# A change to a kernel

A Trainium2 kernel in Tile. Each change is traced through the code before it is run; then its result is given, and at the end why.

## The inputs

From the reference program:

~~~python
kernel_name = 'mk_gnn_resnorm_d1_gnn_r8_3e2c7a'
_drawn_inputs = setup_inputs
def setup_inputs(seed: int=0):
    np.random.seed(seed)
    _w = jnp.asarray
    def _rec_inputs():
        import jax
        import jax.numpy as jnp
        _gk = jax.random.key(seed)
        x = -0.000202 + 1 * jax.random.normal(jax.random.fold_in(_gk, 1), (12500, 128), jnp.float32)
        _s = jax.random.randint(jax.random.fold_in(_gk, 2), (200000,), 0, 12500, jnp.int32)
        _d = jax.random.randint(jax.random.fold_in(_gk, 3), (200000,), 0, 12500, jnp.int32)
        _loop = jnp.arange(12500, dtype=jnp.int32)
        src = jnp.concatenate([_s, _d, _loop])
        dst = jnp.concatenate([_d, _s, _loop])
        _o = jnp.argsort(dst, stable=True)
        src = src[_o]
        dst = dst[_o]
        return (x, src, dst)
    x, src, dst = _rec_inputs()
    def _L0_gnn_setup():
        import jax, jax.numpy as jnp
        import numpy as np
        N_NODES = 6250
        N_EDGES = 100000
        DIM = 128
        ATTN_DIM = 64
        key = jax.random.key(seed)
        ks = jax.random.split(key, 8)
        X = jax.random.normal(ks[0], (N_NODES, DIM), dtype=jnp.float32)
        edge_index = jax.random.randint(ks[1], (2, N_EDGES), 0, N_NODES, dtype=jnp.int64)
        s = 1.0 / np.sqrt(DIM)
        sa = 1.0 / np.sqrt(ATTN_DIM)
        Wq = jax.random.uniform(ks[2], (DIM, ATTN_DIM), jnp.float32, -s, s)
        Wk = jax.random.uniform(ks[3], (DIM, ATTN_DIM), jnp.float32, -s, s)
        Wphi = jax.random.uniform(ks[4], (ATTN_DIM,), jnp.float32, -sa, sa)
        Wy_w = jax.random.uniform(ks[5], (DIM, DIM), jnp.float32, -s, s)
        Wy_b = jax.random.uniform(ks[6], (DIM,), jnp.float32, -s, s)
        We = jax.random.uniform(ks[7], (ATTN_DIM, DIM), jnp.float32, -sa, sa)
        return {'X': X, 'edge_index': edge_index, 'Wq': Wq, 'Wk': Wk, 'Wphi': Wphi, 'Wy_w': Wy_w, 'Wy_b': Wy_b, 'We': We}
    _L0_gnn_all = _L0_gnn_setup()
    _L0_gnn_in = {k: v for k, v in _L0_gnn_all.items() if k in ('Wq', 'Wk', 'Wphi', 'Wy_w', 'Wy_b', 'We')}
    del _L0_gnn_all
    return {'x': x, 'src': src, 'dst': dst, 'L0_gnn_Wq': _L0_gnn_in['Wq'], 'L0_gnn_Wk': _L0_gnn_in['Wk'], 'L0_gnn_Wphi': _L0_gnn_in['Wphi'], 'L0_gnn_Wy_w': _L0_gnn_in['Wy_w'], 'L0_gnn_Wy_b': _L0_gnn_in['Wy_b'], 'L0_gnn_We': _L0_gnn_in['We']}
def setup_inputs(seed=0):
    import zlib
    import numpy as np
    out = dict(_drawn_inputs(seed))
    spreads = {}
    factors = {}
    for name, (base, spread) in spreads.items():
        noise = np.random.default_rng([zlib.crc32(name.encode()), seed]).standard_normal(out[name].shape)
        drawn = base * np.exp(spread * noise) if base else spread * noise
        out[name] = jnp.asarray(drawn.astype(out[name].dtype))
    for name, factor in factors.items():
        out[name] = (out[name] * factor).astype(out[name].dtype)
    return out
~~~

## The kernel

This version passes the check below.

~~~python
from contextlib import ExitStack
import concourse.bass as bass
import concourse.tile as tile
from concourse import bass_isa, mybir
from concourse.masks import make_identity
from concourse._compat import with_exitstack
F32 = mybir.dt.float32
I32 = mybir.dt.int32
AF = mybir.ActivationFunctionType
ALU = mybir.AluOpType
AX = mybir.AxisListType
PSUM = bass.MemoryType.PSUM
DRAM = bass.MemoryType.DRAM
P = 128
N_ACC = 2
GROUP = 6
BODY = 48
CHUNK = 7
EPS = 1e-5
@with_exitstack
def kernel_body(
    ctx: ExitStack,
    tc: tile.TileContext,
    x: bass.AP,
    src: bass.AP,
    dst: bass.AP,
    wq: bass.AP,
    wk: bass.AP,
    wphi: bass.AP,
    wy: bass.AP,
    wyb: bass.AP,
    we: bass.AP,
    out: bass.AP,
):
    nc = tc.nc
    N, D = x.shape
    A = wq.shape[1]
    E = src.shape[0]
    R = D + 1 + A
    NB = -(-N // P)
    NFULL = N // P
    LAST = N - NFULL * P
    NPAD = NB * P
    NROWS = NPAD + P
    NCHUNK = NB // CHUNK
    assert NB % CHUNK == 0 and NFULL == NB - 1
    const = ctx.enter_context(tc.tile_pool(name="const", bufs=1))
    dram = ctx.enter_context(tc.tile_pool(name="dram", bufs=1, space=DRAM))
    kv_tab = dram.tile([NPAD, R], F32, name="kv_tab")
    q_tab = dram.tile([NPAD, A], F32, name="q_tab")
    accs = [dram.tile([NROWS, R], F32, name=f"acc{i}") for i in range(N_ACC)]
    xs = const.tile([P, NB, D], F32, name="xs")
    nc.vector.memset(xs[:, NFULL, :], 0.0)
    for c in range(NCHUNK):
        b0, b1 = c * CHUNK, min((c + 1) * CHUNK, NFULL)
        nc.sync.dma_start(
            out=xs[:, b0:b1, :], in_=x[b0 * P : b1 * P, :].rearrange("(c p) d -> p c d", p=P)
        )
    nc.sync.dma_start(out=xs[:LAST, NFULL, :], in_=x[NFULL * P : N, :])
    wall = const.tile([P, D + 2 * A], F32, name="wall")
    nc.scalar.dma_start(out=wall[:, 0:D], in_=wy)
    nc.scalar.dma_start(out=wall[:, D : D + A], in_=wk)
    nc.scalar.dma_start(out=wall[:, D + A : D + 2 * A], in_=wq)
    bias = const.tile([P, D], F32, name="bias")
    nc.scalar.dma_start(out=bias, in_=wyb.partition_broadcast(P))
    phi = const.tile([P, A], F32, name="phi")
    nc.scalar.dma_start(out=phi, in_=wphi.partition_broadcast(P))
    we_sb = const.tile([A, D], F32, name="we_sb")
    nc.scalar.dma_start(out=we_sb, in_=we)
    ident = const.tile([P, P], F32, name="ident")
    make_identity(nc, ident)
    before = const.tile([P, P], F32, name="before")
    nc.gpsimd.memset(before, 1.0)
    nc.gpsimd.affine_select(
        out=before, in_=before, compare_op=ALU.is_gt, fill=0.0, base=0,
        pattern=[[-1, P]], channel_multiplier=1,
    )
    spare = const.tile([P, 1], F32, name="spare")
    nc.gpsimd.iota(
        spare, pattern=[[0, 1]], base=NPAD, channel_multiplier=1,
        allow_small_or_imprecise_dtypes=True,
    )
    eps = const.tile([P, 1], F32, name="eps")
    nc.vector.memset(eps, EPS)
    nshift = const.tile([P, 1], F32, name="nshift")
    nc.vector.tensor_reduce(nshift, phi, AX.X, ALU.add, apply_absolute_value=True)
    nc.vector.tensor_scalar(nshift, nshift, -64.0, 0.0, op0=ALU.add, op1=ALU.max)
    nc.vector.tensor_scalar_mul(nshift, nshift, -1.0)
    smax = const.tile([P, 1], F32, name="smax")
    nc.vector.memset(smax, -3.0e38)
    per = NROWS * R // P
    part = per // 9
    assert per * P == NROWS * R and part * 9 == per
    with tc.tile_pool(name="zero", bufs=1) as zp:
        zero = zp.tile([P, part], F32, name="zero")
        nc.gpsimd.memset(zero, 0.0)
        for acc in accs:
            flat = acc.rearrange("n r -> (n r)").rearrange("(p f) -> p f", p=P)
            for i in range(9):
                nc.scalar.dma_start(out=flat[:, i * part : (i + 1) * part], in_=zero)
        with tc.tile_pool(name="prj", bufs=2) as pp, tc.tile_pool(
            name="prj_t", bufs=3
        ) as tp, tc.tile_pool(name="prj_ps", bufs=3, space=PSUM) as ps:
            for c in range(NCHUNK):
                kvs = pp.tile([P, CHUNK, R], F32, name="kvs")
                qs = pp.tile([P, CHUNK, A], F32, name="qs")
                nc.gpsimd.memset(kvs[:, :, D : D + 1], 1.0)
                for j in range(CHUNK):
                    pt = ps.tile([P, P], F32, name="pt")
                    nc.tensor.transpose(pt, xs[:, c * CHUNK + j, :], ident)
                    xt = tp.tile([P, P], F32, name="xt")
                    nc.vector.tensor_copy(xt, pt)
                    po = ps.tile([P, D + 2 * A], F32, name="po")
                    nc.tensor.matmul(po, lhsT=xt, rhs=wall, start=True, stop=True)
                    nc.vector.tensor_tensor(kvs[:, j, 0:D], po[:, 0:D], bias, ALU.add)
                    nc.scalar.copy(kvs[:, j, D + 1 : R], po[:, D : D + A])
                    nc.scalar.copy(qs[:, j, :], po[:, D + A : D + 2 * A])
                rows = slice(c * CHUNK * P, (c + 1) * CHUNK * P)
                nc.sync.dma_start(
                    out=kv_tab[rows, :].rearrange("(c p) r -> p c r", p=P), in_=kvs
                )
                nc.sync.dma_start(
                    out=q_tab[rows, :].rearrange("(c p) a -> p c a", p=P), in_=qs
                )
    with tc.tile_pool(name="idx", bufs=2) as ip, tc.tile_pool(
        name="rows", bufs=4
    ) as rp, tc.tile_pool(name="wrk", bufs=3) as wp, tc.tile_pool(
        name="sel_ps", bufs=3, space=PSUM
    ) as sps, tc.tile_pool(name="sum_ps", bufs=3, space=PSUM) as ups:
        def edges(first, nt, n):
            ld = "(p t) -> p t"
            isrc = ip.tile([P, BODY], I32, name="isrc")
            idst = ip.tile([P, BODY], I32, name="idst")
            nc.sync.dma_start(
                out=isrc[:n, :nt], in_=src[bass.ds(first, n * nt)].rearrange(ld, p=n)
            )
            nc.sync.dma_start(
                out=idst[:n, :nt], in_=dst[bass.ds(first, n * nt)].rearrange(ld, p=n)
            )
            fsrc = ip.tile([P, BODY], F32, name="fsrc")
            nc.vector.tensor_copy(fsrc[:n, :nt], isrc[:n, :nt])
            scores = ip.tile([P, BODY], F32, name="scores")
            groups = [(g, min(GROUP, nt - g)) for g in range(0, nt, GROUP)]
            def gather(g, m):
                kv = rp.tile([P, GROUP, R], F32, name="kv")
                q = rp.tile([P, GROUP, A], F32, name="q")
                for j in range(m):
                    t = g + j
                    nc.gpsimd.indirect_dma_start(
                        out=kv[:n, j, :], out_offset=None, in_=kv_tab,
                        in_offset=bass.IndirectOffsetOnAxis(ap=idst[:n, t : t + 1], axis=0),
                    )
                    nc.gpsimd.indirect_dma_start(
                        out=q[:n, j, :], out_offset=None, in_=q_tab,
                        in_offset=bass.IndirectOffsetOnAxis(ap=isrc[:n, t : t + 1], axis=0),
                    )
                return kv, q
            def compute(g, m, kv, q):
                sels = []
                for j0 in range(0, m, 2):
                    srow = sps.tile([P, 2, P], F32, name="srow")
                    for j in range(j0, min(j0 + 2, m)):
                        nc.tensor.transpose(
                            srow[:n, j - j0, :n],
                            fsrc[:n, g + j : g + j + 1].to_broadcast([n, n]),
                            ident[:n, :n],
                        )
                    sels.append(srow)
                seen = wp.tile([P, GROUP], F32, name="seen")
                for j in range(m):
                    scr = wp.tile([P, P], F32, name="scr")
                    nc.vector.scalar_tensor_tensor(
                        scr[:n, :n], sels[j // 2][:n, j % 2, :n], fsrc[:n, g + j : g + j + 1],
                        before[:n, :n], op0=ALU.is_equal, op1=ALU.mult,
                        accum_out=seen[:n, j : j + 1],
                    )
                off = wp.tile([P, GROUP], F32, name="off")
                nc.vector.tensor_scalar(
                    off[:n, :m], fsrc[:n, g : g + m], spare[:n, 0:1], -1.0,
                    op0=ALU.subtract, op1=ALU.mult,
                )
                mov = wp.tile([P, GROUP], F32, name="mov")
                nc.vector.scalar_tensor_tensor(
                    mov[:n, :m], seen[:n, :m], 0.5, off[:n, :m], op0=ALU.is_gt, op1=ALU.mult
                )
                to = wp.tile([P, GROUP], I32, name="to")
                nc.vector.tensor_tensor(to[:n, :m], mov[:n, :m], fsrc[:n, g : g + m], ALU.add)
                e = kv[:n, :m, D + 1 : R]
                nc.vector.tensor_tensor(e, e, q[:n, :m, :], ALU.add)
                nc.scalar.activation(e, e, AF.Tanh)
                we_ = wp.tile([P, GROUP, A], F32, name="we_")
                nc.vector.tensor_tensor(
                    we_[:n, :m, :], e, phi[:n].unsqueeze(1).to_broadcast([n, m, A]), ALU.mult
                )
                nc.vector.tensor_reduce(scores[:n, g : g + m], we_[:n, :m, :], AX.X, ALU.add)
                w = wp.tile([P, GROUP], F32, name="w")
                nc.scalar.activation(
                    w[:n, :m], scores[:n, g : g + m], AF.Exp, bias=nshift[:n, 0:1]
                )
                for j0 in range(0, m, 2):
                    k = min(2, m - j0)
                    pu = ups.tile([P, 2, R], F32, name="pu")
                    for j in range(j0, j0 + k):
                        sel = wp.tile([P, P], F32, name="sel")
                        nc.vector.tensor_scalar(
                            sel[:n, :n], sels[j // 2][:n, j % 2, :n],
                            fsrc[:n, g + j : g + j + 1], w[:n, j : j + 1],
                            op0=ALU.is_equal, op1=ALU.mult,
                        )
                        nc.tensor.matmul(
                            pu[:n, j - j0, :], lhsT=sel[:n, :n], rhs=kv[:n, j, :],
                            start=True, stop=True,
                        )
                    su = wp.tile([P, 2, R], F32, name="su", bufs=6)
                    nc.scalar.copy(su[:n, :k, :], pu[:n, :k, :])
                    for j in range(j0, j0 + k):
                        nc.gpsimd.indirect_dma_start(
                            out=accs[(g + j) % N_ACC],
                            out_offset=bass.IndirectOffsetOnAxis(
                                ap=to[:n, j : j + 1], axis=0
                            ),
                            in_=su[:n, j - j0, :], in_offset=None, compute_op=ALU.add,
                        )
            ahead = [gather(*groups[0])]
            for i, (g, m) in enumerate(groups):
                if i + 1 < len(groups):
                    ahead.append(gather(*groups[i + 1]))
                compute(g, m, *ahead.pop(0))
            most = wp.tile([P, 1], F32, name="most")
            nc.vector.tensor_reduce(most[:n], scores[:n, :nt], AX.X, ALU.max)
            nc.vector.tensor_tensor(smax[:n], smax[:n], most[:n], ALU.max)
        full = E // P
        loops = full // BODY
        with tc.For_i(0, loops * BODY * P, BODY * P) as i:
            edges(i, BODY, P)
        done = loops * BODY * P
        if full % BODY:
            edges(done, full % BODY, P)
            done += (full % BODY) * P
        if done < E:
            edges(done, 1, E - done)
    floor = const.tile([P, 1], F32, name="floor")
    nc.gpsimd.partition_all_reduce(floor, smax, P, bass_isa.ReduceOp.max)
    nc.scalar.activation(floor, floor, AF.Exp, bias=nshift[:, 0:1])
    nc.vector.tensor_scalar_mul(floor, floor, 1e-9)
    with tc.tile_pool(name="fin", bufs=2) as fp, tc.tile_pool(
        name="fin_t", bufs=3
    ) as tp, tc.tile_pool(name="fin_ps", bufs=3, space=PSUM) as ps:
        for c in range(NCHUNK):
            rows = slice(c * CHUNK * P, (c + 1) * CHUNK * P)
            parts = []
            for a, acc in enumerate(accs):
                s = fp.tile([P, CHUNK, R], F32, name=f"s{a}")
                (nc.sync if a % 2 else nc.scalar).dma_start(
                    out=s, in_=acc[rows, :].rearrange("(c p) r -> p c r", p=P)
                )
                parts.append(s)
            s = parts[0]
            for more in parts[1:]:
                nc.gpsimd.tensor_add(s, s, more)
            rden = fp.tile([P, CHUNK], F32, name="rden")
            nc.vector.tensor_scalar(rden, s[:, :, D], floor[:, 0:1], None, op0=ALU.add)
            nc.vector.reciprocal(rden, rden)
            y = fp.tile([P, CHUNK, D], F32, name="y")
            mv = fp.tile([P, CHUNK, 2], F32, name="mv")
            for j in range(CHUNK):
                pt = ps.tile([A, P], F32, name="pt")
                nc.tensor.transpose(pt, s[:, j, D + 1 : R], ident)
                et = tp.tile([A, P], F32, name="et")
                nc.scalar.copy(et, pt)
                po = ps.tile([P, D], F32, name="po")
                nc.tensor.matmul(po, lhsT=et, rhs=we_sb, start=True, stop=True)
                nc.vector.tensor_tensor(y[:, j, :], po, s[:, j, 0:D], ALU.add)
                nc.vector.scalar_tensor_tensor(
                    y[:, j, :], y[:, j, :], rden[:, j : j + 1], xs[:, c * CHUNK + j, :],
                    op0=ALU.mult, op1=ALU.add,
                )
                st = tp.tile([P, 6], F32, name="st")
                nc.vector.bn_stats(st, y[:, j, :])
                nc.vector.bn_aggr(mv[:, j, :], st)
            rstd = fp.tile([P, CHUNK], F32, name="rstd")
            nc.scalar.activation(rstd, mv[:, :, 1], AF.Sqrt, bias=eps[:, 0:1])
            nc.vector.reciprocal(rstd, rstd)
            for j in range(CHUNK):
                nc.vector.tensor_scalar(
                    y[:, j, :], y[:, j, :], mv[:, j, 0:1], rstd[:, j : j + 1],
                    op0=ALU.subtract, op1=ALU.mult,
                )
            b0, b1 = c * CHUNK, min((c + 1) * CHUNK, NFULL)
            nc.sync.dma_start(
                out=out[b0 * P : b1 * P, :].rearrange("(c p) d -> p c d", p=P),
                in_=y[:, : b1 - b0, :],
            )
            if b1 < (c + 1) * CHUNK:
                nc.sync.dma_start(out=out[NFULL * P : N, :], in_=y[:LAST, CHUNK - 1, :])
_INS = ['x', 'src', 'dst', 'L0_gnn_Wq', 'L0_gnn_Wk', 'L0_gnn_Wphi', 'L0_gnn_Wy_w', 'L0_gnn_Wy_b', 'L0_gnn_We']
_OUTS = [((12500, 128), 'float32')]
def kernel(**inputs):
    import numpy as _np
    import concourse.bacc as _bacc
    import concourse.tile as _tile
    from concourse import mybir as _mybir
    from concourse.bass_utils import run_bass_kernel_spmd as _run
    nc = _bacc.Bacc("TRN2", target_bir_lowering=False, num_devices=1)
    arrays, args = {}, []
    for name in _INS:
        a = _np.ascontiguousarray(inputs[name])
        arrays[f"in_{name}_dram"] = a
        args.append(nc.dram_tensor(f"in_{name}_dram", a.shape, _mybir.dt.from_np(a.dtype), kind="ExternalInput").ap())
    for i, (shape, dtype) in enumerate(_OUTS):
        dt = _mybir.dt.from_np(_np.dtype(dtype))
        args.append(nc.dram_tensor(f"out_{i}_dram", shape, dt, kind="ExternalOutput").ap())
    with _tile.TileContext(nc) as tc:
        kernel_body(tc, *args)
    r = _run(nc, [arrays], core_ids=[0])
    got = tuple(r.results[0][f"out_{i}_dram"] for i in range(len(_OUTS)))
    return got[0]
~~~

## The check

Each version is built for the chip and then run in the instruction-level simulator with its race detector on. The run must end, and the outputs must be finite and agree with the reference within bounds. A version can fail by a data race, a semaphore race, a deadlock, NaN or inf, wrong values, a read of memory that it has not written, or a refusal by the build. The simulator fills memory that was never written with NaN and refuses most reads of bytes that still belong to an earlier tile. Tile gives a tile its slot at its first write; tiles of one tag take their slots in the order in which the code first writes them, while other ready work may be reordered; a deadlock over slots is found when the kernel is built.

## Change 1, to the kernel above

~~~diff
--- before.py
+++ after.py
@@ -5,6 +5,7 @@
 from concourse.masks import make_identity
 from concourse._compat import with_exitstack
 F32 = mybir.dt.float32
+BF16 = mybir.dt.bfloat16
 I32 = mybir.dt.int32
 AF = mybir.ActivationFunctionType
 ALU = mybir.AluOpType
@@ -12,26 +13,671 @@
 PSUM = bass.MemoryType.PSUM
 DRAM = bass.MemoryType.DRAM
 P = 128
+EPS = 1e-5
+G = 4
+DEEP = 12
+SOON = 8
+NCB = 14
+ENDS = (8, 4, 2)
+PAD = float.fromhex("0x1.fffffep+0")
+FAR = 256.0
+KEY0 = 1 << 29
+SPLIT = (
+    ((0, 128),),
+    ((32, 64), (64, 128), (0, 32)),
+    ((64, 128), (0, 64)),
+    ((96, 128), (0, 96)),
+)
 N_ACC = 2
 GROUP = 6
 BODY = 48
 CHUNK = 7
-EPS = 1e-5
+def gnn_resnorm(tc, x, src, dst, wq, wk, wphi, wy, wyb, we, out):
+    nc = tc.nc
+    with tc.tile_pool(name="flag", bufs=1) as fp:
+        flag = fp.tile([1, 1], I32, name="flag")
+        one_pass(tc, x, src, dst, wq, wk, wphi, wy, wyb, we, out, flag)
+        bad = nc.values_load(flag, min_val=0, max_val=1)
+        with tc.If(bad > 0):
+            general(tc, x, src, dst, wq, wk, wphi, wy, wyb, we, out)
+def symmetry(nc, pool, mps, src, dst, ident, iota, row, bad):
+    E = src.shape[0]
+    C = 1
+    while C * P < E + 1:
+        C *= 2
+    LC = C.bit_length() - 1
+    LP = 7
+    n = E // P
+    rem = E - n * P
+    W = n + 1 if rem else n
+    ka = pool.tile([P, C], F32, name="ka")
+    kb = pool.tile([P, C], F32, name="kb")
+    for t, s in ((ka, src), (kb, dst)):
+        i = t.bitcast(I32)
+        if rem:
+            nc.vector.memset(i[:, n : n + 1], 0)
+            nc.scalar.dma_start(out=i[:rem, n : n + 1], in_=s[n * P : E].unsqueeze(1))
+        nc.scalar.dma_start(out=i[:, :n], in_=s[0 : n * P].rearrange("(p f) -> p f", p=P))
+    yield
+    CH = 1024
+    tmp = [pool.tile([P, CH], F32, name=f"tmp{i}") for i in range(3)]
+    for c in range(0, W, CH):
+        m = min(CH, W - c)
+        s, d = ka.bitcast(I32)[:, c : c + m], kb.bitcast(I32)[:, c : c + m]
+        lo, hi = tmp[0].bitcast(I32)[:, :m], tmp[1].bitcast(I32)[:, :m]
+        eq = tmp[2][:, :m]
+        nc.vector.tensor_tensor(lo, s, d, ALU.min)
+        yield
+        nc.vector.tensor_tensor(hi, s, d, ALU.max)
+        yield
+        nc.vector.tensor_tensor(eq, s, d, ALU.is_equal)
+        yield
+        nc.vector.tensor_tensor(s, s, d, ALU.is_lt)
+        yield
+        nc.vector.tensor_scalar(lo, lo, 15, KEY0, op0=ALU.logical_shift_left, op1=ALU.bitwise_or)
+        yield
+        nc.vector.tensor_single_scalar(hi, hi, 1, op=ALU.logical_shift_left)
+        yield
+        nc.vector.tensor_tensor(lo, lo, hi, ALU.bitwise_or)
+        yield
+        nc.vector.tensor_tensor(lo, lo, s, ALU.bitwise_or)
+        yield
+        nc.vector.scalar_tensor_tensor(
+            ka[:, c : c + m], eq, PAD, tmp[0][:, :m], op0=ALU.mult, op1=ALU.max
+        )
+        yield
+    nc.vector.memset(ka[:, W:], PAD)
+    rowi = pool.tile([P, 1], I32, name="rowi")
+    nc.vector.tensor_copy(rowi, row)
+    biti = pool.tile([P, LP], I32, name="biti")
+    for b in range(LP):
+        nc.vector.tensor_scalar(
+            biti[:, b : b + 1], rowi, b, 1, op0=ALU.logical_shift_right, op1=ALU.bitwise_and
+        )
+    sgn = pool.tile([P, LP], F32, name="sgn")
+    nc.vector.tensor_scalar(sgn, biti, -2.0, 1.0, op0=ALU.mult, op1=ALU.add)
+    turn = pool.tile([P, LP + 1], F32, name="turn")
+    nc.vector.tensor_copy(turn[:, 0:1], sgn[:, 0:1])
+    nc.vector.tensor_copy(turn[:, LP : LP + 1], sgn[:, LP - 1 : LP])
+    nc.vector.tensor_tensor(turn[:, 1:LP], sgn[:, 0 : LP - 1], sgn[:, 1:LP], ALU.mult)
+    yield
+    cur, nxt = ka, kb
+    def halves(d):
+        nonlocal cur, nxt
+        i = cur.rearrange("p (c s d) -> p c s d", s=2, d=d)
+        o = nxt.rearrange("p (c s d) -> p c s d", s=2, d=d)
+        for s, op in enumerate((ALU.min, ALU.max)):
+            nc.vector.tensor_tensor(o[:, :, s, :], i[:, :, 0, :], i[:, :, 1, :], op)
+            yield
+        cur, nxt = nxt, cur
+    def both_ways(d, k):
+        nonlocal cur, nxt
+        pat = "p (b w c s d) -> p b w c s d"
+        i = cur.rearrange(pat, w=2, s=2, d=d, c=2**k // (2 * d))
+        o = nxt.rearrange(pat, w=2, s=2, d=d, c=2**k // (2 * d))
+        for w in range(2):
+            for s in range(2):
+                op = ALU.max if s != w else ALU.min
+                nc.vector.tensor_tensor(
+                    o[:, :, w, :, s, :], i[:, :, w, :, 0, :], i[:, :, w, :, 1, :], op
+                )
+                if s:
+                    yield
+        cur, nxt = nxt, cur
+    def transposed():
+        nonlocal cur, nxt
+        for c in range(0, C, 4 * P):
+            pt = mps.tile([P, 512], F32, name="mps")
+            for j in range(4):
+                nc.tensor.transpose(
+                    pt[:, j * P : (j + 1) * P], cur[:, c + j * P : c + (j + 1) * P], ident
+                )
+            nc.scalar.copy(nxt[:, c : c + 4 * P], pt)
+            yield
+        cur, nxt = nxt, cur
+    for k in range(1, LC):
+        for j in reversed(range(k)):
+            yield from both_ways(2**j, k)
+    for k in range(LC, LC + LP + 1):
+        for c in range(0, C, C // 2):
+            v = cur[:, c : c + C // 2]
+            nc.scalar.activation(v, v, AF.Copy, scale=turn[:, k - LC : k - LC + 1])
+            yield
+        if k > LC:
+            yield from transposed()
+            for j in reversed(range(k - LC)):
+                yield from halves(2**j)
+            yield from transposed()
+        for j in reversed(range(LC)):
+            yield from halves(2**j)
+    ki = cur.bitcast(I32)
+    nk = C // CH
+    follow = pool.tile([P, 1], I32, name="follow")
+    nc.sync.dma_start(out=follow[0 : P - 1, :], in_=ki[1:P, 0:1])
+    nc.sync.dma_start(out=follow[P - 1 : P, :], in_=ki[P - 1 : P, C - 1 : C])
+    up = pool.tile([P, nk], F32, name="up")
+    for c in range(nk):
+        t = tmp[0].bitcast(I32)
+        nc.vector.tensor_single_scalar(t, ki[:, c * CH : (c + 1) * CH], 1, op=ALU.bitwise_and)
+        yield
+        nc.vector.tensor_reduce(up[:, c : c + 1], t, AX.X, ALU.add)
+        yield
+    tot = pool.tile([P, 1], F32, name="tot")
+    nc.vector.tensor_reduce(tot, up, AX.X, ALU.add)
+    nc.vector.tensor_scalar(tot, tot, 2.0, -float(C), op0=ALU.mult, op1=ALU.add)
+    lower = pool.tile([P, P], F32, name="lower")
+    nc.vector.tensor_scalar(lower, iota, row[:, 0:1], None, op0=ALU.is_gt)
+    pt = mps.tile([P, 512], F32, name="mps")
+    nc.tensor.matmul(pt[:, 0:1], lhsT=lower, rhs=tot, start=True, stop=True)
+    run = pool.tile([P, nk + 1], F32, name="run")
+    nc.vector.tensor_copy(run[:, 0:1], pt[:, 0:1])
+    yield
+    off = pool.tile([P, nk], F32, name="off")
+    for c in range(nk):
+        a = c * CH
+        di, d1, s = tmp[0].bitcast(I32), tmp[1], tmp[2]
+        nc.vector.tensor_single_scalar(di, ki[:, a : a + CH], 1, op=ALU.bitwise_and)
+        yield
+        nc.vector.tensor_scalar(d1, di, -1.0, None, op0=ALU.add)
+        yield
+        nc.vector.tensor_tensor_scan(
+            s, di, d1, run[:, c : c + 1], op0=ALU.add, op1=ALU.add
+        )
+        yield
+        nc.vector.tensor_copy(run[:, c + 1 : c + 2], s[:, CH - 1 : CH])
+        m = CH if c < nk - 1 else CH - 1
+        nc.vector.tensor_tensor(
+            di[:, :m], ki[:, a : a + m], ki[:, a + 1 : a + 1 + m], ALU.bitwise_xor
+        )
+        if m < CH:
+            nc.vector.tensor_tensor(di[:, m:], ki[:, C - 1 : C], follow, ALU.bitwise_xor)
+        yield
+        nc.vector.scalar_tensor_tensor(d1, di, 1.5, s, op0=ALU.is_gt, op1=ALU.mult)
+        yield
+        nc.vector.tensor_reduce(
+            off[:, c : c + 1], d1, AX.X, ALU.max, apply_absolute_value=True
+        )
+        yield
+    nc.vector.tensor_reduce(bad, off, AX.X, ALU.max)
+    yield
 @with_exitstack
-def kernel_body(
-    ctx: ExitStack,
-    tc: tile.TileContext,
-    x: bass.AP,
-    src: bass.AP,
-    dst: bass.AP,
-    wq: bass.AP,
-    wk: bass.AP,
-    wphi: bass.AP,
-    wy: bass.AP,
-    wyb: bass.AP,
-    we: bass.AP,
-    out: bass.AP,
-):
+def one_pass(ctx, tc, x, src, dst, wq, wk, wphi, wy, wyb, we, out, flag):
+    nc = tc.nc
+    N, D = x.shape
+    A = wq.shape[1]
+    E = src.shape[0]
+    R = D + A + 1
+    PITCH = 256
+    NB = -(-N // P)
+    NFULL = N // P
+    LAST = N - NFULL * P
+    NT = -(-E // P)
+    NTB = -(-NT // P)
+    reme = E - (NT - 1) * P
+    def window(t):
+        c = (P * t + P // 2) * N / E
+        return max(0, min((NB * P - P) // 32, round((c - P // 2) / 32)))
+    win = [window(t) for t in range(NT)]
+    groups = [(t, min(G, NT - t)) for t in range(0, NT, G)]
+    NG = len(groups)
+    NCH = NB // NCB
+    assert NB == NCH * NCB == (NCH - 1) * NCB + sum(ENDS) and NFULL == NB - 1
+    norms = {c * NCB + NCB: c * NCB for c in range(NCH - 1)}
+    b = (NCH - 1) * NCB
+    for m in ENDS:
+        norms[b + m] = b
+        b += m
+    const = ctx.enter_context(tc.tile_pool(name="const", bufs=1))
+    idxp = ctx.enter_context(tc.tile_pool(name="idxp", bufs=3))
+    xp = ctx.enter_context(tc.tile_pool(name="xp", bufs=3))
+    nump = ctx.enter_context(tc.tile_pool(name="nump", bufs=2))
+    wk1 = ctx.enter_context(tc.tile_pool(name="wk1", bufs=2))
+    wk2 = ctx.enter_context(tc.tile_pool(name="wk2", bufs=3))
+    qwp = ctx.enter_context(tc.tile_pool(name="qwp", bufs=8))
+    qp = ctx.enter_context(tc.tile_pool(name="qp", bufs=8))
+    accp = ctx.enter_context(tc.tile_pool(name="accp", bufs=6))
+    bps = ctx.enter_context(tc.tile_pool(name="bps", bufs=1, space=PSUM))
+    xps = ctx.enter_context(tc.tile_pool(name="xps", bufs=1, space=PSUM))
+    qps = ctx.enter_context(tc.tile_pool(name="qps", bufs=1, space=PSUM))
+    dps = ctx.enter_context(tc.tile_pool(name="dps", bufs=2, space=PSUM))
+    aps = ctx.enter_context(tc.tile_pool(name="aps", bufs=2, space=PSUM))
+    mps = ctx.enter_context(tc.tile_pool(name="mps", bufs=1, space=PSUM))
+    idx_rows = {}
+    def load_idx(b):
+        if b >= NTB:
+            return
+        r = []
+        n = min(P, E // P - b * P)
+        for s, name, pad in ((src, "srow", 0), (dst, "drow", N - 1)):
+            t = idxp.tile([P, P], I32, name=name)
+            if n < P:
+                nc.vector.memset(t, pad)
+            nc.sync.dma_start(
+                out=t[:n, :], in_=s[b * P * P : (b * P + n) * P].rearrange("(t p) -> t p", p=P)
+            )
+            if n < P and reme < P:
+                nc.sync.dma_start(out=t[n : n + 1, :reme], in_=s[E - reme : E].unsqueeze(0))
+            r.append(t)
+        idx_rows[b] = r
+    xs = {}
+    def load_x(c):
+        if c >= NCH:
+            return
+        b0, b1 = c * NCB, c * NCB + NCB
+        xs[c] = xp.tile([P, NCB, D], F32, name="xs")
+        parts = [(b0, b1)] if c else [(0, 2), (2, b1)]
+        for p0, p1 in parts:
+            p2 = min(p1, NFULL)
+            if p1 > NFULL:
+                nc.vector.memset(xs[c][:, NFULL - b0, :], 0.0)
+            nc.sync.dma_start(
+                out=xs[c][:, p0 - b0 : p2 - b0, :],
+                in_=x[p0 * P : p2 * P, :].rearrange("(c p) d -> p c d", p=P),
+            )
+            if p1 > NFULL:
+                nc.sync.dma_start(out=xs[c][:LAST, NFULL - b0, :], in_=x[NFULL * P : N, :])
+    load_idx(0)
+    wins = const.tile([P, 2 * A + D], F32, name="wins")
+    nc.scalar.dma_start(out=wins[:, 0:A], in_=wk)
+    nc.scalar.dma_start(out=wins[:, A : 2 * A], in_=wq)
+    phi = const.tile([P, A + 1], F32, name="phi")
+    nc.scalar.dma_start(out=phi[:, 0:A], in_=wphi.partition_broadcast(P))
+    nc.scalar.dma_start(out=wins[:, 2 * A :], in_=wy)
+    web = const.tile([A + 1, D], F32, name="web")
+    nc.scalar.dma_start(out=web[0:A, :], in_=we)
+    nc.scalar.dma_start(out=web[A : A + 1, :], in_=wyb.unsqueeze(0))
+    load_x(0)
+    load_idx(1)
+    load_x(1)
+    ident = const.tile([P, P], F32, name="ident")
+    make_identity(nc, ident)
+    identb = const.tile([P, P], BF16, name="identb")
+    nc.vector.tensor_copy(identb, ident)
+    iota = const.tile([P, P], F32, name="iota")
+    nc.gpsimd.iota(iota, pattern=[[1, P]], base=0, channel_multiplier=0,
+                   allow_small_or_imprecise_dtypes=True)
+    row = const.tile([P, 1], F32, name="row")
+    nc.gpsimd.iota(row, pattern=[[0, 1]], base=0, channel_multiplier=1,
+                   allow_small_or_imprecise_dtypes=True)
+    other = const.tile([P, P], BF16, name="other")
+    nc.vector.tensor_scalar(other, ident, FAR, -FAR, op0=ALU.mult, op1=ALU.add)
+    eps = const.tile([P, 1], F32, name="eps")
+    nc.vector.memset(eps, EPS)
+    ones = const.tile([1, P], F32, name="ones")
+    nc.vector.memset(ones, 1.0)
+    wk_s, wq_s, wy_s = wins[:, 0:A], wins[:, A : 2 * A], wins[:, 2 * A :]
+    shift = phi[:, A : A + 1]
+    nc.vector.tensor_reduce(shift, phi[:, 0:A], AX.X, ALU.add, apply_absolute_value=True)
+    nc.vector.tensor_scalar(shift, shift, -64.0, 0.0, op0=ALU.add, op1=ALU.max)
+    nc.vector.tensor_scalar_mul(shift, shift, -1.0)
+    mean = const.tile([P, 2], F32, name="mean")
+    nc.vector.tensor_reduce(mean[:, 0:1], wy_s, AX.X, ALU.add)
+    nc.vector.tensor_reduce(mean[: A + 1, 1:2], web, AX.X, ALU.add)
+    nc.vector.tensor_scalar_mul(mean[:, 0:1], mean[:, 0:1], 1.0 / D)
+    nc.vector.tensor_scalar_mul(mean[: A + 1, 1:2], mean[: A + 1, 1:2], 1.0 / D)
+    wy_c = const.tile([P, D], F32, name="wy_c")
+    nc.vector.tensor_scalar(wy_c, wy_s, mean[:, 0:1], None, op0=ALU.subtract)
+    web_c = const.tile([A + 1, D], F32, name="web_c")
+    nc.vector.tensor_scalar(web_c, web, mean[: A + 1, 1:2], None, op0=ALU.subtract)
+    scores = const.tile([P, NTB * P], F32, name="scores")
+    den = const.tile([P, NB], F32, name="den")
+    dfl = const.tile([P, NB], F32, name="dfl")
+    smax = const.tile([P, 1], F32, name="smax")
+    nc.vector.memset(smax, -3.0e38)
+    least = const.tile([P, NTB], F32, name="least")
+    most = const.tile([P, NTB], F32, name="most")
+    base = const.tile([P, NTB], F32, name="base")
+    for t in (least, most, base):
+        nc.vector.memset(t, 0.0)
+    uneven = const.tile([P, 1], F32, name="uneven")
+    bufs = [const.tile([P, G, PITCH], F32, name=f"xe{i}") for i in range(DEEP)]
+    for b in bufs:
+        nc.vector.memset(b[:, :, R - 1 : R], 1.0)
+    ctx.enter_context(tc.manual_schedule())
+    idx = {}
+    def prep_idx(b):
+        rs, rd = idx_rows.pop(b)
+        n = min(P, NT - b * P)
+        f = idxp.tile([P, P], F32, name="rowf")
+        nc.vector.tensor_copy(f, rs)
+        pt = mps.tile([P, 512], F32, name="mps")
+        nc.tensor.transpose(pt[:, 0:P], f, ident)
+        isrc = idxp.tile([P, P], I32, name="isrc")
+        nc.vector.tensor_copy(isrc, pt[:, 0:P])
+        yield
+        da = idxp.tile([P, P], I32, name="da")
+        nc.vector.tensor_single_scalar(da, rd, P - 1, op=ALU.bitwise_and)
+        dm = idxp.tile([P, P], BF16, name="dm")
+        nc.vector.tensor_copy(dm, da)
+        idx[b] = (isrc, dm)
+        idx.pop(b - 3, None)
+        load_idx(b + 1)
+        yield
+        brow = idxp.tile([1, P], F32, name="brow")
+        t = b * P
+        while t < b * P + n:
+            t1 = t
+            while t1 < b * P + n and win[t1] == win[t]:
+                t1 += 1
+            nc.vector.memset(brow[:, t - b * P : t1 - b * P], 32.0 * win[t])
+            t = t1
+        yield
+        pt = mps.tile([P, 512], F32, name="mps")
+        nc.tensor.matmul(pt[:n, 0:1], lhsT=brow[:, :n], rhs=ones[:, 0:1], start=True, stop=True)
+        nc.vector.tensor_copy(base[:n, b : b + 1], pt[:n, 0:1])
+        nc.vector.tensor_reduce(least[:n, b : b + 1], rd[:n, :], AX.X, ALU.min)
+        nc.vector.tensor_reduce(most[:n, b : b + 1], rd[:n, :], AX.X, ALU.max)
+    qs = {}
+    def prep_q(b):
+        c, j = divmod(b, NCB)
+        if c and not j:
+            load_x(c + 1)
+        xb = xs[c][:, j, :]
+        pt = mps.tile([P, 512], F32, name="mps")
+        nc.tensor.transpose(pt[:, 0:P], xb, ident)
+        xt = wk2.tile([P, P], F32, name="xt0")
+        nc.scalar.copy(xt, pt[:, 0:P])
+        sx = wk2.tile([P, 1], F32, name="sx")
+        scr = wk2.tile([P, D], F32, name="scr")
+        nc.scalar.activation(scr, xb, AF.Copy, scale=-1.0 / D, accum_out=sx)
+        nc.scalar.activation(xb, xb, AF.Identity, bias=sx[:, 0:1])
+        yield
+        pq = mps.tile([P, 512], F32, name="mps")
+        nc.tensor.matmul(pq[:, 0:A], lhsT=xt, rhs=wq_s, start=True, stop=True)
+        qs[b] = qp.tile([P, 3, A], BF16, name="qs")
+        qs.pop(b - 8, None)
+        q = wk2.tile([P, A], F32, name="q")
+        nc.scalar.copy(q, pq[:, 0:A])
+        yield
+        for i in range(3):
+            nc.vector.tensor_copy(qs[b][:, i, :], q)
+            if i < 2:
+                nc.vector.tensor_tensor(q, q, qs[b][:, i, :], ALU.subtract)
+        yield
+    qws = {}
+    def prep_w(w):
+        b, r = divmod(w, 4)
+        qw = qwp.tile([P, 3, A], BF16, name="qw")
+        nc.sync.dma_start(out=qw[32 * r : P], in_=qs[b][32 * r : P])
+        if r:
+            nc.sync.dma_start(out=qw[0 : 32 * r], in_=qs[b + 1][0 : 32 * r])
+        qws[w] = qw
+    st = {}
+    def gather(g):
+        t0, m = groups[g]
+        xe = bufs[g % DEEP]
+        isrc = idx[t0 // P][0]
+        for j in range(m):
+            k = (t0 + j) % P
+            nc.gpsimd.indirect_dma_start(
+                out=xe[:, j, 0:D], out_offset=None, in_=x,
+                in_offset=bass.IndirectOffsetOnAxis(ap=isrc[:, k : k + 1], axis=0),
+            )
+    def stage1(g):
+        t0, m = groups[g]
+        xe = bufs[g % DEEP]
+        dm = idx[t0 // P][1]
+        bc = bps.tile([P, G, P], F32, name="bc")
+        for j in range(m):
+            t = (t0 + j) % P
+            nc.tensor.matmul(bc[:, j, :], lhsT=identb[:, t : t + 1].to_broadcast([P, P]),
+                             rhs=dm, start=True, stop=True)
+        selT = wk1.tile([P, G, P], BF16, name="selT")
+        nc.vector.tensor_scalar(
+            selT[:, :m, :], bc[:, :m, :], row[:, 0:1], None, op0=ALU.is_equal
+        )
+        xp_ = xps.tile([P, G, P], F32, name="xTp")
+        for j in range(m):
+            nc.tensor.transpose(xp_[:, j, :], xe[:, j, 0:D], ident)
+        xT = wk1.tile([P, G, P], F32, name="xT")
+        nc.scalar.copy(xT[:, :m, :], xp_[:, :m, :])
+        st[g] = (selT, xT)
+    def stage2(g):
+        t0, m = groups[g]
+        xe = bufs[g % DEEP]
+        selT, xT = st.pop(g)
+        qk = qps.tile([P, G, A], F32, name="qk")
+        far = dps.tile([P, G, P], F32, name="far")
+        for j in range(m):
+            nc.tensor.matmul(qk[:, j, :], lhsT=xT[:, j, :], rhs=wk_s, start=True, stop=False)
+            for i in range(3):
+                nc.tensor.matmul(qk[:, j, :], lhsT=selT[:, j, :], rhs=qws[win[t0 + j]][:, i, :],
+                                 start=False, stop=i == 2)
+            nc.tensor.matmul(far[:, j, :], lhsT=selT[:, j, :], rhs=other, start=True, stop=True)
+        nc.scalar.activation(xe[:, :m, D : D + A], qk[:, :m, :], AF.Tanh)
+        st["far", g] = far
+    def stage3(g):
+        t0, m = groups[g]
+        xe = bufs[g % DEEP]
+        far = st.pop(("far", g))
+        nonlocal scored
+        scored = t0 + m
+        ep = wk1.tile([P, G, A + 1], F32, name="ep")
+        nc.vector.tensor_tensor(
+            ep[:, :m, :], xe[:, :m, D:R], phi.unsqueeze(1).to_broadcast([P, m, A + 1]), ALU.mult
+        )
+        nc.vector.tensor_reduce(scores[:, t0 : t0 + m], ep[:, :m, :], AX.X, ALU.add)
+        sel = wk1.tile([P, G, P], F32, name="sel")
+        for j in range(m):
+            nc.scalar.activation(
+                sel[:, j, :], far[:, j, :], AF.Exp, bias=scores[:, t0 + j : t0 + j + 1]
+            )
+        st["sel", g] = sel
+    accs = {}
+    def acc(b):
+        if b not in accs:
+            accs[b] = accp.tile([P, R], F32, name="acc")
+            nc.vector.memset(accs[b], 0.0)
+        return accs[b]
+    nums = {}
+    def finish(b, a):
+        c, j = divmod(b, NCB)
+        if not j:
+            nums[c] = nump.tile([P, NCB, D], F32, name="num")
+        pt = mps.tile([P, 512], F32, name="mps")
+        nc.tensor.transpose(pt[:, 0:P], a[:, 0:D], ident)
+        nc.tensor.transpose(pt[: A + 1, P : 2 * P], a[:, D:R], ident)
+        ut = wk2.tile([P, P], F32, name="ut")
+        et = wk2.tile([A + 1, P], F32, name="et")
+        nc.scalar.copy(ut, pt[:, 0:P])
+        nc.scalar.copy(et, pt[: A + 1, P : 2 * P])
+        nc.scalar.copy(den[:, b : b + 1], a[:, R - 1 : R])
+        yield
+        pn = mps.tile([P, 512], F32, name="mps")
+        nc.tensor.matmul(pn[:, 0:D], lhsT=ut, rhs=wy_c, start=True, stop=False)
+        nc.tensor.matmul(pn[:, 0:D], lhsT=et, rhs=web_c, start=False, stop=True)
+        nc.scalar.copy(nums[c][:, j, :], pn[:, 0:D])
+        if b + 1 in norms:
+            rest.append(norm(norms[b + 1], b + 1))
+    seen = 0
+    scored = 0
+    def floor_of():
+        nonlocal seen
+        t1 = scored
+        if t1 > seen:
+            top = wk1.tile([P, 1], F32, name="top")
+            full = t1 - (t1 == NT)
+            nc.vector.tensor_reduce(top, scores[:, seen:full], AX.X, ALU.max)
+            nc.vector.tensor_tensor(smax, smax, top, ALU.max)
+            if full < t1:
+                nc.vector.tensor_tensor(
+                    smax[:reme], smax[:reme], scores[:reme, full:t1], ALU.max
+                )
+            seen = t1
+        pt = mps.tile([P, 512], F32, name="mps")
+        nc.tensor.transpose(pt[:1, 0:P], smax, ident)
+        m1 = wk2.tile([1, 1], F32, name="m1")
+        nc.vector.tensor_reduce(m1, pt[:1, 0:P], AX.X, ALU.max)
+        yield
+        pf = mps.tile([P, 512], F32, name="mps")
+        nc.tensor.matmul(pf[:, 0:1], lhsT=ones, rhs=m1, start=True, stop=True)
+        floor = wk1.tile([P, 1], F32, name="floor")
+        nc.scalar.activation(floor, pf[:, 0:1], AF.Exp)
+        nc.vector.tensor_scalar_mul(floor, floor, 1e-9)
+        yield
+        return floor
+    def norm(b0, b1):
+        n = b1 - b0
+        c, j = divmod(b0, NCB)
+        num, xc = nums[c][:, j : j + n, :], xs[c][:, j : j + n, :]
+        floor = yield from floor_of()
+        nc.vector.tensor_scalar(dfl[:, b0:b1], den[:, b0:b1], floor[:, 0:1], None, op0=ALU.add)
+        rden = wk1.tile([P, NCB], F32, name="rden")
+        nc.vector.reciprocal(rden[:, :n], dfl[:, b0:b1])
+        var = wk1.tile([P, NCB], F32, name="var")
+        yield
+        for j in range(n):
+            nc.vector.scalar_tensor_tensor(
+                num[:, j, :], num[:, j, :], rden[:, j : j + 1], xc[:, j, :],
+                op0=ALU.mult, op1=ALU.add,
+            )
+            scr = wk2.tile([P, D], F32, name="scr")
+            nc.scalar.activation(scr, num[:, j, :], AF.Square, accum_out=var[:, j : j + 1])
+            if j % 2:
+                yield
+        rstd = wk1.tile([P, NCB], F32, name="rstd")
+        nc.scalar.activation(rstd[:, :n], var[:, :n], AF.Sqrt, bias=eps[:, 0:1], scale=1.0 / D)
+        nc.vector.reciprocal(rstd[:, :n], rstd[:, :n])
+        for j in range(n):
+            if j % 2:
+                nc.scalar.activation(num[:, j, :], num[:, j, :], AF.Copy, scale=rstd[:, j : j + 1])
+            else:
+                nc.vector.tensor_scalar(
+                    num[:, j, :], num[:, j, :], rstd[:, j : j + 1], None, op0=ALU.mult
+                )
+            if j % 4 == 3:
+                yield
+        b2 = min(b1, NFULL)
+        if b2 > b0:
+            nc.sync.dma_start(
+                out=out[b0 * P : b2 * P, :].rearrange("(c p) d -> p c d", p=P),
+                in_=num[:, : b2 - b0, :],
+            )
+        if b1 > NFULL:
+            nc.sync.dma_start(out=out[NFULL * P : N, :], in_=num[:LAST, NFULL - b0, :])
+        if b1 == c * NCB + NCB:
+            del xs[c], nums[c]
+    pending = []
+    cur = {}
+    def stage4(g):
+        t0, m = groups[g]
+        xe = bufs[g % DEEP]
+        sel = st.pop(("sel", g))
+        for j in range(m):
+            t = t0 + j
+            w = win[t]
+            first = t == 0 or win[t - 1] != w
+            last = t == NT - 1 or win[t + 1] != w
+            if first:
+                cur["u"] = aps.tile([P, 512], F32, name="u")
+            u = cur["u"]
+            n = P if t < NT - 1 else reme
+            nc.tensor.matmul(u[:, 0:R], lhsT=sel[:n, j, :], rhs=xe[:n, j, 0:R],
+                             start=first, stop=last)
+            if last:
+                b, r = divmod(w, 4)
+                for p0, p1 in SPLIT[r]:
+                    a = acc(b + (p1 <= 32 * r))
+                    nc.vector.tensor_tensor(
+                        a[p0:p1, :], u[p0:p1, 0:R], a[p0:p1, :], ALU.add
+                    )
+                nxt = win[t + 1] // 4 if t < NT - 1 else NB
+                for bb in sorted(accs):
+                    if bb < nxt:
+                        pending.append((bb, accs.pop(bb)))
+    prep = []
+    ends = []
+    rest = []
+    next_idx = next_q = next_w = 0
+    def step(tasks):
+        while tasks:
+            try:
+                next(tasks[0])
+                return True
+            except StopIteration:
+                tasks.pop(0)
+        return False
+    def windows(w):
+        prep_w(w)
+        if False:
+            yield
+    def ask_idx(g):
+        nonlocal next_idx
+        while g < NG and next_idx * P < sum(groups[g]):
+            prep.append(prep_idx(next_idx))
+            next_idx += 1
+    def ask_q(g):
+        nonlocal next_q, next_w
+        wl = win[sum(groups[min(g, NG - 1)]) - 1]
+        while next_w <= wl:
+            while next_q < min(NB, next_w // 4 + 2):
+                prep.append(prep_q(next_q))
+                next_q += 1
+            prep.append(windows(next_w))
+            next_w += 1
+    sort = [symmetry(nc, const, mps, src, dst, ident, iota, row, uneven)]
+    ask_idx(DEEP - 1)
+    while step(prep):
+        pass
+    for g in range(min(DEEP, NG)):
+        gather(g)
+    ask_q(SOON - 1)
+    while step(prep):
+        pass
+    for g in range(NG + 3):
+        if 0 <= g - 2 < NG:
+            stage3(g - 2)
+        if g < NG:
+            stage1(g)
+        if 0 <= g - 3 < NG:
+            stage4(g - 3)
+        if 0 <= g - 1 < NG:
+            stage2(g - 1)
+        h = g - 3 + DEEP
+        if DEEP <= h < NG:
+            while groups[h][0] // P not in idx:
+                step(prep)
+            gather(h)
+        ask_idx(h + SOON)
+        ask_q(g + SOON)
+        while g + 1 < NG and win[sum(groups[g + 1]) - 1] not in qws:
+            step(prep)
+        for b in pending:
+            ends.append(finish(*b))
+        pending.clear()
+        step(prep) or step(ends) or step(rest)
+        step(sort)
+        if g % 4 == 0:
+            step(prep) or step(ends) or step(rest)
+    print("left", len(prep), len(ends), len(rest), len(sort))
+    while step(ends) or step(rest) or step(sort):
+        pass
+    last_floor = []
+    def at_last():
+        last_floor.append((yield from floor_of()))
+    rest.append(at_last())
+    while step(rest):
+        pass
+    floor = last_floor[0]
+    nc.vector.tensor_scalar(den, den, floor[:, 0:1], None, op0=ALU.add)
+    nc.vector.tensor_tensor(den, den, dfl, ALU.not_equal)
+    bad = const.tile([P, 4], F32, name="bad")
+    nc.vector.tensor_reduce(bad[:, 0:1], den, AX.X, ALU.max)
+    nc.vector.tensor_tensor(least, base, least, ALU.is_gt)
+    nc.vector.tensor_reduce(bad[:, 1:2], least, AX.X, ALU.max)
+    nc.vector.tensor_tensor(most, most, base, ALU.subtract)
+    nc.vector.tensor_single_scalar(most, most, P - 0.5, op=ALU.is_gt)
+    nc.vector.tensor_reduce(bad[:, 2:3], most, AX.X, ALU.max)
+    nc.vector.tensor_copy(bad[:, 3:4], uneven)
+    badm = const.tile([P, 1], F32, name="badm")
+    nc.vector.tensor_reduce(badm, bad, AX.X, ALU.max)
+    pt = mps.tile([P, 512], F32, name="mps")
+    nc.tensor.transpose(pt[:1, 0:P], badm, ident)
+    worst = const.tile([1, 1], F32, name="worst")
+    nc.vector.tensor_reduce(worst, pt[:1, 0:P], AX.X, ALU.max)
+    nc.vector.tensor_single_scalar(flag, worst, 0.0, op=ALU.is_gt)
+@with_exitstack
+def general(ctx, tc, x, src, dst, wq, wk, wphi, wy, wyb, we, out):
     nc = tc.nc
     N, D = x.shape
     A = wq.shape[1]
@@ -311,7 +957,7 @@
         dt = _mybir.dt.from_np(_np.dtype(dtype))
         args.append(nc.dram_tensor(f"out_{i}_dram", shape, dt, kind="ExternalOutput").ap())
     with _tile.TileContext(nc) as tc:
-        kernel_body(tc, *args)
+        gnn_resnorm(tc, *args)
     r = _run(nc, [arrays], core_ids=[0])
     got = tuple(r.results[0][f"out_{i}_dram"] for i in range(len(_OUTS)))
     return got[0]
~~~

### Trace

1. The hunks in order.
   - Constants: adds `BF16`, `G`, `DEEP`, `SOON`, `SPLIT`, `PAD` and `KEY0`.
   - `gnn_resnorm`: a one-element `flag`, then `one_pass`, then `tc.If(bad > 0)` around `general`.
   - `symmetry`: a generator that sorts edge keys in `ka`/`kb` and uses `tmp0..2` and the `mps` bank.
   - `one_pass`: fifteen pools of its own, eight PSUM banks, twelve fixed `xe` buffers, four stages, and generator tasks under `tc.manual_schedule()`.
   - `general`: the former body under a new name.
   - Entry: calls `gnn_resnorm`.

2. Sizes. N=12500, E=412500, NB=98, NFULL=97, LAST=84, NT=3223, NTB=26, reme=84, R=193. The assertion gives 98 = 6·14+8+4+2, which holds. There are 806 groups, the last with m=3.

3. Does SBUF fit?
   - `const`: twelve `xe` take 49152 B, `ka`/`kb` 32768, `tmp` 12288, `scores` 13312, and the rest about 7 KB, so about 114.5 KB.
   - Other pools: idxp 9984, xp 21504, nump 14336, wk1 about 12.8 KB, wk2 about 7.1 KB, qwp 3072, qp 3072, accp about 4.8 KB.
   - The total is near 187 KiB. The Trainium skill's SBUF page gives about 208 KiB usable. It fits, and these pools close before `general` opens its own.

4. PSUM: bps 1, xps 1, qps 1, dps 2, aps 2, mps 1 make exactly 8 banks. `bc`, `xTp` and `far` are 4·128·4 = 2048 B each, one bank; `qk` is 1024 B.

5. `mps` has one slot shared by interleaved generators. Does any `mps` tile stay live across a `yield`? In `prep_idx`, `prep_q`, `finish`, `floor_of` and `transposed`, the copy or reduce out of `pt`/`pq`/`pn`/`pf` precedes the next `yield`. None stays live, so program order cannot cycle over that slot.

6. Stage rotation. Iteration g runs stage3(g-2), stage1(g), stage4(g-3), stage2(g-1).
   - `sel` has two live: sel(g-2) is written, then sel(g-3) read. sel(g-4) was read one iteration earlier, so bufs=2 suffices.
   - `selT`/`xT`: g is written before g-1 is read, again two.
   - `far(g-1)` is written after far(g-2) was read. `u` is replaced only after `last`.

7. Gather: h = g-3+12 uses `bufs[(g-3)%12]`, whose last reader, stage4(g-3), stands above it. First trip: g=3, h=12, buffer 0. The gather writes columns 0:D; stage2 writes D:D+A; column R-1 keeps the 1.0 of the initial memset. Every column read has been written.

8. Windows. A tile moves 128/33 = 3.88 nodes, so a window lasts 8.25 tiles and none is skipped. Unread windows span groups g..g+8, 36 tiles, at most 6 of the 8 `qw` slots. The last window is 388: b=97, r=0, which needs `qs[97]` only; window 387 needs `qs[96]` and `qs[97]`. `next_q < min(NB, next_w // 4 + 2)` queues both before `windows(w)`.

9. Can `accp` (6 slots) starve while `step(prep)` takes precedence over `ends`? One block lasts 8.25 groups, giving about 10.3 steps. It costs 3 for `prep_q`, 1 for `finish`, about 1 for `norm` and 0.75 for `prep_idx`, near 5.75. The worst bunch, `prep_idx` plus `prep_q`, is 6 steps, under one block. Two open accumulators plus one or two waiting stay below 6.

10. `xs` has 3 slots. `load_x(c+1)` comes at `prep_q(14c)`, some three blocks ahead of use. `norm` of chunk c-2 has had about 11 blocks for its 13 yields, so its readers are earlier. The same slack covers `num` with 2.

11. `load_idx(1)` is called before the loop and again by `prep_idx(0)`, which is a suspicious duplicate. It takes a third `srow`/`drow` slot, and the first copy of block 1 is never read. `load_idx(2)` then needs a free slot, and block 0's final reads of `rd` end in `prep_idx(0)`, drained before. No cycle arises.

12. Tail. Block 25 has n=22: a memset of the whole tile, then rows 0..21, then row 22 columns :84. Stage4 uses `n = reme` on tile 3222, and `floor_of` leaves that column out except `[:reme]`. `brow` is written for 23 columns and read as `[:, :n]`. `xs` row block 97 is zeroed before its 84 rows arrive.

13. Accumulation bits. Each `qk` group of four matmuls ends before the next `start=True` clears the bank's bits. The PSUM page says bits are cleared and data kept, so earlier columns stand. `u` has its own bank for a whole window. The two transposes of `finish` do not accumulate.

14. Values. The kernel formerly summed by `src`, gathering kv by `dst`; the new one sums by `dst`, gathering `src`. The edge list holds both directions, and `symmetry` tests this.
   - `far` is 0 or -256; Exp of score-256 underflows to zero, since scores are held to at most 64.
   - Removing row means from `wy` and `web`, and from `xs` after its transpose, makes the output mean zero, so Square over D gives the variance.
   - The last column of `xe` feeds the bias through `web`'s row 64 and also feeds `den`.

15. Keys. `KEY0` with a 14-bit lo at bit 15 gives positive normal floats up to PAD = 0x3FFFFFFF, so no NaN pattern occurs. `kb[:, W:]` is unwritten at first, but the first `both_ways` writes all of it before it becomes `cur`. `ka[:, W:]` gets PAD. Turning by ±1 is exact. The sort needs about 580 steps against 806 groups.

16. Does a wrong flag hurt? Random drift of `dst` is some 10 to 20 nodes against about 45 of slack. The floor, about 1e-9·exp(max), is far below one ulp of den. The flag should be 0. Were it 1, `general` would rewrite `out` with passing code.

17. Operand legality. `SPLIT` slices start at 0, 32, 64 or 96, with equal starts for `u` and the accumulator, and only one input from PSUM. `both_ways` has three free dimensions. GpSimd touches no PSUM; bf16 goes only to SBUF; `wins`, `ones` and `web` match in contraction rows. The internals of `manual_schedule`, `values_load` and a loop inside `If` are not printed.

18. No fault was found. The riskiest access is the 7th accumulator's first write into a reused `acc` slot, closed by `step(prep) or step(ends) or step(rest)` with the second call at `g % 4 == 0`. What remains is builder behaviour in the unprinted calls. The forecast is a pass.

Verdict before the run: it passes the check (chance of passing: 80 in 100).

### Result

The version passed the check.

## Why change 1 passed

A near version deadlocked:

~~~text
DeadlockException: Deadlock detected!
Tile xs_15787 (needed by I-15788, InstDMACopy from kernel.py::276) is waiting for a slot of tag 'xs' (without tag= or offset=, a tile's tag is its name) of pool 'xp' (bufs=3); all of that tag's slots are held by xs_117, xs_124, xs_7562.
If the tiles on a line above must be live at the same time, raise bufs= for their tag or give some of them another tag.
  line 962, in kernel: with _tile.TileContext(nc) as tc:
~~~

From that version to this one (the hunks that bear on the fault; 5 others are left out):

~~~diff
--- before.py
+++ after.py
@@ -373,9 +370,8 @@
     qs = {}
     def prep_q(b):
-        c = chunk_of[b]
-        b0 = chunks[c][0]
-        if b == b0 and c:
+        c, j = divmod(b, NCB)
+        if c and not j:
             load_x(c + 1)
-        xb = xs[c][:, b - b0, :]
+        xb = xs[c][:, j, :]
         pt = mps.tile([P, 512], F32, name="mps")
         nc.tensor.transpose(pt[:, 0:P], xb, ident)
@@ -492,8 +487,7 @@
         nc.tensor.matmul(pn[:, 0:D], lhsT=ut, rhs=wy_c, start=True, stop=False)
         nc.tensor.matmul(pn[:, 0:D], lhsT=et, rhs=web_c, start=False, stop=True)
-        nc.scalar.copy(nums[c][:, b - b0, :], pn[:, 0:D])
-        yield
-        if b == b1 - 1:
-            rest.append(norm(c))
+        nc.scalar.copy(nums[c][:, j, :], pn[:, 0:D])
+        if b + 1 in norms:
+            rest.append(norm(norms[b + 1], b + 1))
     seen = 0
     scored = 0
@@ -604,5 +600,6 @@
     def windows(w):
         prep_w(w)
-        yield
+        if False:
+            yield
     def ask_idx(g):
         nonlocal next_idx
~~~

The place that broke in the near version is the reuse of the three `xs` slots. In issue order, the last reads of chunk 0, made in `norm`, must come before `prep_q(28)` calls `load_x(c + 1)` for the fourth tile. `norm` sits in `rest`, which inside the main loop runs only in `step(prep) or step(ends) or step(rest)`: leftover turns.

This version keeps enough turns. A block lasts about 8.25 groups, or 10.3 turns. `prep_q` takes 3, `prep_idx` about 0.77 and `finish` 1, leaving about 5.5. Between the end of block 13 and `prep_q(28)` lie about 11.8 blocks, so roughly 65 turns are free for the 13 yields of `norm`.

The near version's `windows` had a bare `yield`, which costs four turns a block, and `finish` had a second one. Demand ahead of `rest` rose to about 9.8 turns, leaving around 6 for the 13, and the last read of `xs` in `norm` comes only in its tenth turn. Its message fits: `xs_15787` waits while `xs_117`, `xs_124` and `xs_7562` hold every slot, likely chunks 3, 0, 1 and 2. The `if False:` around the `yield` makes `windows` free.

The ground is in the message and the check's text: a tile gets its slot at its first write, and while all of its tag's slots are held that write waits. Where each engine keeps the code's order too, as `tc.manual_schedule()` presumably makes it, a write placed before the last read of the slot it needs waits for ever if that read depends on the write or on work queued behind it. The near build produced no program. Nothing here was run on a chip.

The trace in hindsight. Step 10 decided it: "about 11 blocks for its 13 yields" is the right comparison, supported by step 9's turn count. Step 10 is false in "some three blocks ahead of use": the chunk fetched by `load_x(c + 1)` at `prep_q(14c)` is first read at `prep_q(14c+14)`, 14 blocks later. Step 18's "riskiest access is the 7th accumulator's first write" picked the wrong slot: the near run broke at the fourth `xs` tile, which step 10 had already closed.

The recounts hold: 806 groups, 580 sort steps, 5.75 turns per block, eight banks.

The result settles the slot, space and build doubts, including step 17's unprinted `manual_schedule` and `values_load`. It does not show whether step 16's flag was 0.

To carry over. When hand-scheduled generators share turns by priority, count every `yield`, even an empty one, ahead of the task whose reads free a slot, and compare the turns left with that task's own yields before the tag's next tile is first written.
